# A change to a kernel

A Trainium2 kernel in Tile. Each change is traced through the code before it is run; then its result is given, and at the end why.

## The inputs

The reference program's inputs, by name, type and shape:

~~~text
L0_attn_u: float32 [2, 1024, 1024]
L0_attn_Lambda_ri: float32 [64, 2]
L0_attn_p_ri: float32 [64, 2]
L0_attn_q_ri: float32 [64, 2]
L0_attn_Vc_ri: float32 [64, 64, 2]
L0_attn_Ct_ri: float32 [1, 64, 2]
L0_attn_Bp: float32 [64, 1]
L0_attn_D: float32 [1]
L0_attn_log_step: float32 [1]
L0_ffn_gate_qweight: int32 [128, 2752]
L0_ffn_gate_scales: float32 [8, 2752]
L0_ffn_gate_qzeros: int32 [8, 344]
L0_ffn_gate_g_idx: int32 [1024]
L0_ffn_up_qweight: int32 [128, 2752]
L0_ffn_up_scales: float32 [8, 2752]
L0_ffn_up_qzeros: int32 [8, 344]
L0_ffn_up_g_idx: int32 [1024]
L0_ffn_down_qweight: int32 [344, 1024]
L0_ffn_down_scales: float32 [21, 1024]
L0_ffn_down_qzeros: int32 [21, 128]
L0_ffn_down_g_idx: int32 [2752]
~~~

## The kernel

This version passes the check below. Parts that the changes do not touch are left out, as marked.

~~~python
import math
from contextlib import ExitStack
import concourse.bass as bass
import concourse.tile as tile
from concourse import mybir
from concourse.masks import make_identity
from concourse._compat import with_exitstack
F32 = mybir.dt.float32
BF16 = mybir.dt.bfloat16
F16 = mybir.dt.float16
I32 = mybir.dt.int32
I8 = mybir.dt.int8
U8 = mybir.dt.uint8
U16 = mybir.dt.uint16
F32R = mybir.dt.float32r
AF = mybir.ActivationFunctionType
ALU = mybir.AluOpType
AX = mybir.AxisListType
ET = mybir.EngineType
PSUM = bass.MemoryType.PSUM
DRAM = bass.MemoryType.DRAM
P = 128
HID = 1024
INTER = 2752
TOK = 2048
TB = 512
NT = TB // P
NC = HID // P
NF = (INTER + P - 1) // P
GK = 8
GD = 21
TW = 6
WIDE = INTER // P
HALF = INTER - WIDE * P
WAVES = [list(range(3 * w, 3 * w + 3)) for w in range(5)] + [[15, 16], [17, 18], [19, 20]]
STEPS = [(w, g) for w in range(len(WAVES)) for g in range(GK)]
NH = HID // 512
EIGHT = 8.0
LIFT = 2.0**20
NST = 64
EPS = 1e-5
# ... lines 42 to 44 left out
ROUND = 12582912.0
def width(f):
    return min(P, INTER - f * P)
# ... lines 48 to 79 left out
):
# ... lines 81 to 83 left out
    const = ctx.enter_context(tc.tile_pool(name="const", bufs=1))
    small = ctx.enter_context(tc.tile_pool(name="small", bufs=2))
    xpool = ctx.enter_context(tc.tile_pool(name="x", bufs=10))
    xtpool = ctx.enter_context(tc.tile_pool(name="xT", bufs=1))
    hpool = ctx.enter_context(tc.tile_pool(name="h", bufs=2 * NF))
    wpool = ctx.enter_context(tc.tile_pool(name="w", bufs=5))
    bpool = ctx.enter_context(tc.tile_pool(name="bytes", bufs=6))
    qpool = ctx.enter_context(tc.tile_pool(name="q", bufs=4))
    gpool = ctx.enter_context(tc.tile_pool(name="g", bufs=3))
    hfpool = ctx.enter_context(tc.tile_pool(name="hf", bufs=3))
    ypool = ctx.enter_context(tc.tile_pool(name="y", bufs=4))
    ppool = ctx.enter_context(tc.tile_pool(name="ps", bufs=1, space=PSUM))
    dpool = ctx.enter_context(tc.tile_pool(name="dram", bufs=1, space=DRAM))
    turn_of = list(range(8))
    held = {}
    def bank(name, hold=False):
        i = next(i for i in turn_of if i not in held.values())
        turn_of.remove(i)
        turn_of.append(i)
        tile_ = ppool.tile([P, 512], F32, tag=f"bank{i}", name=name)
        if hold:
            held[id(tile_)] = i
        return tile_
    def acc(name):
        return bank(name, hold=True)
    def give_back(*tiles):
        for tile_ in tiles:
            i = held.pop(id(tile_))
            turn_of.remove(i)
            turn_of.append(i)
    def t4(name):
        return xpool.tile([P, HID], F32, tag="x", name=name)
    def t2(name, dt=F32):
        return hpool.tile([P, 512], dt, tag="h", name=name)
    ident = const.tile([P, P], F32, tag="ident", name="ident")
    make_identity(nc, ident)
    row_t = const.tile([P, 1], F32, tag="row", name="row_t")
    shift_t = const.tile([P, 1], I32, tag="shift", name="shift_t")
    def in_order_of_writing(f, *engines):
        start = len(nc.cur_bb.bb.instructions)
        got = f()
        written = list(nc.cur_bb.bb.instructions)
        for e in engines:
            last = next((i for i in reversed(written[:start]) if i.engine == e), None)
            for ins in written[start:]:
                if ins.engine == e:
                    if last is not None:
                        tc.add_manual_dep(
                            ins,
                            last.name,
                            mybir.DependencyInfo(
                                mybir.DependencyClass.NoSync, mybir.DependencyReason.DATA
                            ),
                            reason="order of writing",
                        )
                    last = ins
        return got
    x = {}
    ln = {}
    def load_x(b, src):
        x[b] = []
        for t in range(NT):
            xt = t4(f"x_{b}_{t}")
            nc.sync.dma_start(xt, src[t])
            x[b].append(xt)
    def rows_of(dram, b):
        return [dram[bass.ds(b * TB + t * P, P), :] for t in range(NT)]
    def moments(b, k):
        for _ in moments_by_tile(b, k):
            pass
    def moments_by_tile(b, k):
        name = f"{b}_{k}"
        stats = small.tile([P, NT, 2, 6], F32, tag="stats", name=f"stats_{name}")
        mv = small.tile([P, NT, 2], F32, tag="mv", name=f"mv_{name}")
        for t in range(NT):
            for i in range(2):
                nc.vector.bn_stats(stats[:, t, i, :], x[b][t][:, bass.ts(i, 512)])
            nc.vector.bn_aggr(mv[:, t, :], stats[:, t, :, :].rearrange("p a s -> p (a s)"))
            yield
        guess(b, k, mv)
    def guess(b, k, mv):
        name = f"{b}_{k}"
        ve = small.tile([P, NT], F32, tag="ve", name=f"ve_{name}")
        nc.vector.tensor_scalar(ve, mv[:, :, 1], EPS, None, ALU.add)
        r = small.tile([P, NT], F32, tag="r", name=f"r_{name}")
        half = small.tile([P, NT], I32, tag="half", name=f"half_{name}")
        nc.vector.tensor_scalar(half, ve.bitcast(I32), 1, None, ALU.logical_shift_right)
        nc.vector.tensor_scalar(
            r.bitcast(I32), half, -1.0, float(0x5F3759DF), ALU.mult, ALU.add
        )
        ln[b] = (mv, ve, r)
    def deviations(b, k, factor=1.0):
        mv, ve, r = ln.pop(b)
        e = small.tile([P, NT], F32, tag="e", name=f"e_{b}_{k}")
        for three in (3.0, 12.0, 768.0):
            nc.vector.tensor_tensor(e, r, r, ALU.mult)
            nc.vector.tensor_tensor(e, e, ve, ALU.mult)
            nc.vector.scalar_tensor_tensor(r, e, three, r, ALU.subtract, ALU.mult)
        nc.vector.tensor_scalar(r, r, -factor / 8192, None, ALU.mult)
        for t in range(NT):
            ln[b, t] = (mv[:, t, 0:1], r[:, t : t + 1], k)
        return r
    def normalized(b, t):
        m, r, k = ln[b, t]
        n = t4(f"xn_{b}_{k}_{t}")
        nc.vector.tensor_scalar(n, x[b][t], m, r, ALU.subtract, ALU.mult)
        return n
    def turned(n, name):
        ps = bank(name)
        for k in range(4):
            nc.tensor.transpose(ps[:, bass.ts(k, P)], n[:, bass.ts(k, P)], ident)
        return ps.rearrange("p (c t) -> p c t", c=4)
    pieces = {}
    def turn(b, t, n, half, by_pool=False):
        k = ln[b, t][2]
        if b not in pieces:
            pieces[b] = [
                xtpool.tile([P, NC, TB], dt, tag=f"xT{w}", name=f"xT{w}_{b}_{k}")
                for w, dt in (("h", F32R), ("l", F16))
            ]
        hi, lo = (a[:, 4 * half : 4 * half + 4, bass.ts(t, P)] for a in pieces[b])
        ps = turned(n, f"pt_{b}_{k}_{t}_{half}")
        if by_pool:
            both = gpool.tile([P, TB], F32, tag="g", name=f"turn_{b}_{k}_{t}_{half}")
            both = both.rearrange("p (c t) -> p c t", c=4)
            nc.scalar.copy(both, ps)
            nc.gpsimd.tensor_copy(hi, both)
            nc.gpsimd.tensor_tensor(lo, both, hi.bitcast(F32), ALU.subtract)
        else:
            nc.scalar.copy(hi, ps)
            nc.vector.tensor_tensor(lo, ps, hi.bitcast(F32), ALU.subtract)
    UNITS = 2 * WIDE + 1
    rat = const.tile([P, UNITS, GK], F32, tag="rat", name="rat")
    ratd = const.tile([P, NC, GD], F32, tag="ratd", name="ratd")
    s_gu = const.tile([P, UNITS, GK], F32, tag="s_gu", name="s_gu")
    s_dn = const.tile([P, NC, GD], F32, tag="s_dn", name="s_dn")
    z_dram = dpool.tile([2 * GK, INTER], I32, tag="z", name="z_dram")
    zd_dram = dpool.tile([GD, HID], I32, tag="zd", name="zd_dram")
    ok = const.tile([P, 8], F32, tag="ok", name="ok")
    flag = const.tile([1, 1], I32, tag="flag", name="flag")
    SEG = 8
    SEGD = 4
    def zero_words(which):
        if which:
            n = HID // 8 // SEGD
            z = t2("zq_1").bitcast(I32)[: GD * SEGD, :n]
            nc.sync.dma_start(z, down_qz.rearrange("g (s n) -> (g s) n", s=SEGD))
            return z
        n = INTER // 8 // SEG
        z = t2("zq_0").bitcast(I32)[:, :n]
        for i, src in enumerate((gate_qz, up_qz)):
            own = slice(GK * SEG * i, GK * SEG * (i + 1))
            nc.scalar.dma_start(z[own], src.rearrange("g (s n) -> (g s) n", s=SEG))
        return z
# ... lines 238 to 256 left out
    def zero_points(which, z):
        p, n = z.shape
        zi, tab = (t2(f"{a}_{which}").bitcast(I32)[:p, : 8 * n] for a in ("zi", "ztab"))
        unpacked_zeros(tab, z, zi)
        dst, seg = (zd_dram, SEGD) if which else (z_dram, SEG)
        nc.sync.dma_start(dst.rearrange("g (s n) -> (g s) n", s=seg), tab)
    def inverse(inv, s, name):
        sq = t2(f"sq_{name}")[:, : s.shape[1]]
        nc.vector.tensor_tensor(sq, s, s, ALU.mult)
        nc.vector.scalar_tensor_tensor(inv, sq, 2.0**-60, s, ALU.is_lt, ALU.add)
        nc.vector.reciprocal(inv, inv)
    def scale_rows(k0, k1, queue=nc.sync):
        n = k1 - k0
        row = t4(f"srow_{k0}") if n > 4 else t2(f"srow_{k0}")
        for m, src in enumerate((gate_s, up_s)):
            queue.dma_start(row[m * GK : (m + 1) * GK, : n * P], src[:, k0 * P : k1 * P])
        if k1 < WIDE:
            return row, None
        half = t2("srow_half")
        for m, src in enumerate((gate_s, up_s)):
            queue.dma_start(half[:GK, m * HALF : (m + 1) * HALF], src[:, WIDE * P :])
        return row, half
# ... lines 279 to 281 left out
        ps = bank(f"ps_s{k0}")
# ... lines 283 to 302 left out
        ps = bank("ps_d")
# ... lines 304 to 322 left out
    def in_range(s, col):
        n = s.shape[1]
        sq = t2(f"rs_{col}")[:, :n]
        nc.vector.tensor_tensor(sq, s, s, ALU.mult)
        for k, (op, lim) in enumerate(((ALU.is_ge, 2.0**-60), (ALU.is_le, 2.0**60))):
            t = t2(f"rg_{col}_{k}")[:, :n]
            nc.vector.tensor_scalar(t, sq, lim, None, op)
            nc.vector.tensor_reduce(ok[:, col + k : col + k + 1], t, AX.X, ALU.min)
    def in_order():
# ... lines 332 to 335 left out
        for dst, src, o in ((row_t, c_row, HID - 2), (shift_t.bitcast(F32), c_shift.bitcast(F32), HID - 1)):
            nc.sync.dma_start(ix[:, o : o + 1], src)
            nc.gpsimd.tensor_copy(dst, ix[:, o : o + 1])
        raw = ix.bitcast(I32)[:32, : 3 * P].rearrange("p (i k) -> p i k", i=3)
        nc.gpsimd.memset(raw, GD - 1)
        for i, src in enumerate((gate_idx, up_idx)):
            nc.sync.dma_start(raw[:GK, i, :], src.rearrange("(g k) -> g k", k=P))
        full = INTER // P
        nc.sync.dma_start(raw[:full, 2, :], down_idx[: full * P].rearrange("(g k) -> g k", k=P))
        nc.sync.dma_start(raw[full : full + 1, 2, : INTER - full * P], down_idx[full * P :].unsqueeze(0))
        f = t4("ixf")[:32, : 3 * P].rearrange("p (i k) -> p i k", i=3)
        nc.vector.tensor_copy(f, raw)
        nc.vector.tensor_scalar(f, f, float(GD - 1), None, ALU.min)
        want = small.tile([32, 1], F32, tag="want", name="want")
        nc.vector.tensor_scalar(want, row_t[:32], float(GD - 1), None, ALU.min)
        nc.vector.tensor_scalar(f, f, want, None, ALU.is_equal)
        nc.vector.tensor_reduce(
            ok[:GK, 4:5], f[:GK, 0:2].rearrange("p i k -> p (i k)"), AX.X, ALU.min
        )
        nc.vector.tensor_reduce(ok[: full + 1, 5:6], f[: full + 1, 2], AX.X, ALU.min)
        all_ok = small.tile([P, 1], F32, tag="all_ok", name="all_ok")
        nc.vector.tensor_reduce(all_ok, ok[:, 0:6], AX.X, ALU.min)
        ps = bank("ps_ok")
        nc.tensor.matmul(ps[:1, :1], all_ok, ok[:, 6:7], start=True, stop=True)
        nc.vector.tensor_scalar(flag, ps[:1, :1], P - 0.5, None, ALU.is_lt)
    def units(w):
        got = [2 * f + i for i in range(2) for f in WAVES[w]]
        return got + [2 * WIDE] * (w == len(WAVES) - 1)
    width_of = lambda w: len(units(w)) * P
    w_q = [
        dpool.tile([HID, width_of(w)], I8, tag=f"wq{w}", name=f"wq{w}") for w in range(len(WAVES))
    ]
    wd_q = [dpool.tile([INTER, 512], I8, tag=f"wdq{a}", name=f"wdq{a}") for a in range(NH)]
    def columns(w):
        f0, f1 = WAVES[w][0], WAVES[w][-1] + 1
        got = [(i, f0 * P, f1 * P) for i in range(2)]
        if w == len(WAVES) - 1:
            got += [(i, WIDE * P, INTER) for i in range(2)]
        o = 0
        for i, lo, hi in got:
            yield slice(o, o + hi - lo), i, lo, hi
            o += hi - lo
    first_tile = bpool.tile([P, width_of(0)], I8, tag="b", name="b_0_0")
    minus_128 = const.tile([P, 1], F32, tag="minus_128", name="minus_128")
    packed = {}
    NIBBLES = 0x78787878
    def fetch(w, queues=(nc.sync, nc.sync)):
        raw = t4(f"raw_{w}").bitcast(I32)[:, : width_of(w)]
        for own, i, lo, hi in columns(w):
            queues[i].dma_start(raw[:, own], (gate_qw, up_qw)[i][:, lo:hi])
        packed[w] = [raw, None]
    def fetch_zeros(w):
        z = t4(f"z_{w}").bitcast(I32)[:, : width_of(w)]
        for own, i, lo, hi in columns(w):
            src = z_dram[GK * i : GK * i + GK, lo:hi]
            nc.sync.dma_start(z[:, own], src.unsqueeze(1).to_broadcast([GK, 16, hi - lo]))
        packed[w][1] = z
    def first_zero_words():
        n = width_of(0) // 8
        z = t2("zq_first").bitcast(I32)[:, :n]
        for queue, (own, i, lo, hi) in zip((nc.sync, nc.scalar), columns(0)):
            own = slice(own.start // 8, own.stop // 8)
            src = (gate_qz, up_qz)[i][:, lo // 8 : hi // 8]
            wide = src.unsqueeze(1).to_broadcast([GK, 16, own.stop - own.start])
            queue.dma_start(z[:, own], wide)
        return z
    def first_split(zq):
        n = width_of(0)
        z, zi, even = (t4(f"{a}_w0").bitcast(I32)[:, :n] for a in ("z", "zi", "even"))
        raw = packed.pop(0)[0]
        unpacked_zeros(z, zq, zi)
        nc.vector.tensor_scalar(even, raw, 3, NIBBLES, ALU.logical_shift_left, ALU.bitwise_and)
        nc.vector.tensor_scalar(raw, raw, 1, NIBBLES, ALU.logical_shift_right, ALU.bitwise_and)
        for part in (even, raw):
            both = part.bitcast(U16)
            nc.vector.tensor_tensor(both, both, z.bitcast(U16), ALU.add)
        nc.vector.tensor_scalar(both, both, 0x8080, None, ALU.bitwise_xor)
        def rest():
            upper = even.bitcast(U16).rearrange("p (n k) -> p n k", k=2)[:, :, 1]
            nc.vector.tensor_scalar(upper, upper, 0x8080, None, ALU.bitwise_xor)
        def dequantize(j):
            q = qpool.tile([P, n], I8, tag="q", name=f"q_0_{j}")
            view = lambda a, dt: a.bitcast(dt).rearrange("p (n k) -> p k n", k=4)[:, j // 2, :]
            if j in (0, 2):
                nc.scalar.activation(q, view(even, U8), AF.Identity, bias=minus_128)
            else:
                nc.gpsimd.tensor_copy(q, view(raw if j % 2 else even, I8))
            nc.sync.dma_start(first_tile[j:P:8], q[: P // 8])
            nc.gpsimd.dma_start(w_q[0].rearrange("(r j) n -> j r n", j=8)[j], q)
        return rest, dequantize
    def signed_bytes(key, raw, even, z):
        nc.vector.tensor_scalar(even, raw, 3, NIBBLES, ALU.logical_shift_left, ALU.bitwise_and)
        yield
        nc.vector.tensor_scalar(raw, raw, 1, NIBBLES, ALU.logical_shift_right, ALU.bitwise_and)
        yield
        for part in (even, raw):
            both = part.bitcast(U16)
            nc.vector.tensor_tensor(both, both, z.bitcast(U16), ALU.add)
            yield
            nc.vector.tensor_scalar(both, both, 0x8080, None, ALU.bitwise_xor)
            yield
        view = lambda a: a.bitcast(I8).rearrange("p (n k) -> p k n", k=4)
        packed[key] = view(even), view(raw)
    def split(w):
        raw, z = packed[w]
        even = t4(f"even_{w}").bitcast(I32)[:, : width_of(w)]
        return signed_bytes(w, raw, even, z)
    def in_pieces(at, hooks_and_steps, pieces):
        held = {}
        def piece(last):
            def step():
                if not held:
                    held[0] = pieces()
                for _ in held[0]:
                    if not last:
                        break
            in_order_of_writing(step, ET.DVE)
        for i, (hooks, s) in enumerate(hooks_and_steps):
            last = i == len(hooks_and_steps) - 1
            at(hooks, s, lambda last=last: piece(last))
    def dequantize(w, j):
        q = qpool.tile([P, width_of(w)], I8, tag="q", name=f"q_{w}_{j}")
        nc.gpsimd.tensor_copy(q, packed[w][j % 2][:, j // 2, :])
        nc.sync.dma_start(w_q[w].rearrange("(r j) n -> j r n", j=8)[j], q)
        if j == 7:
            packed.pop(w)
    def fetch_down(a, rt):
        n = min(P, INTER // 8 - rt * P)
        cs = bass.ts(a, 512)
        both = t4(f"rawd_{a}_{rt}").bitcast(I32)[:n].rearrange("p (i n) -> p i n", i=2)
        nc.sync.dma_start(both[:, 0], down_qw[rt * P : rt * P + n, cs])
        z = t4(f"zd_{a}_{rt}").bitcast(I32)[:n, :512]
        g0 = 8 * rt
        full = min(8, GD - g0)
        src = zd_dram[g0 : g0 + full, cs]
        nc.sync.dma_start(z[: 16 * full], src.unsqueeze(1).to_broadcast([full, 16, 512]))
        if n > 16 * full:
            rest = n - 16 * full
            nc.sync.dma_start(z[16 * full :], zd_dram[GD - 1 : GD, cs].to_broadcast([rest, 512]))
        packed[a, rt] = (both, z)
    def split_down(a, rt):
        both, z = packed[a, rt]
        return signed_bytes((a, rt), both[:, 0], both[:, 1], z)
    def dequantize_down(a, rt, j):
        src = packed[a, rt][j % 2][:, j // 2, :]
        n = src.shape[0]
        q = qpool.tile([P, 512], I8, tag="q", name=f"qd_{a}_{rt}_{j}")[:n]
        nc.gpsimd.tensor_copy(q, src)
        rows = wd_q[a][8 * P * rt : 8 * P * rt + 8 * n]
        nc.sync.dma_start(rows.rearrange("(r j) n -> j r n", j=8)[j], q)
        if j == 7:
            packed.pop((a, rt))
    def first_weights(up, dn, at):
        for w in range(1, len(WAVES)):
            s0 = 8 * w - 12 if w != 2 else 7
            if w > 1:
                in_pieces(at, [(up, s0 - 1)], lambda w=w: split(w))
            else:
                both = lambda: [None for _ in split(1)]
                at(up, 0, lambda both=both: in_order_of_writing(both, *STARTING))
            if 1 < w < len(WAVES) - 1:
                both = lambda w=w: (fetch(w + 1), fetch_zeros(w + 1))
                at(up, s0, lambda both=both: in_order_of_writing(both, ET.SP))
            for j in range(8):
                s = s0 + j if w > 2 else j // 2 + s0 * (w - 1)
                at(up, s, lambda w=w, j=j: dequantize(w, j))
        s0 = len(STEPS) - 12
        when = lambda n: (up, s0 + n) if n < 12 else (dn, (5 * (n - 12)) // 6)
        for n in range(6 * 8):
            k, j = divmod(n, 8)
            a, rt = divmod(k, 3)
            if j == 0:
                at(*when(max(0, n - 7)), lambda a=a, rt=rt: fetch_down(a, rt))
                steps = [when(max(0, n - d)) for d in (4, 3, 3, 2, 1, 0)]
                in_pieces(at, steps, lambda a=a, rt=rt: split_down(a, rt))
            at(*when(n), lambda a=a, rt=rt, j=j: dequantize_down(a, rt, j))
    LOAD, MAKE = 4, 3
    queue = []
    for j in range(TOK // TB * 2):
        queue += [(j, "up", s) for s in range(len(STEPS))]
        queue += [(j, "down", d) for d in range(NH * NF)]
    loaded, made = {}, {}
    def load_bytes(i):
        j, stage, s = queue[i]
        if i == 0:
            loaded[i] = first_tile
            return
        if stage == "up":
            w, g = STEPS[s]
            loaded[i] = t = bpool.tile([P, width_of(w)], I8, tag="b", name=f"b_{j}_{s}")
            nc.sync.dma_start(t, w_q[w][bass.ts(g, P), :])
            return
        a, f = divmod(s, NF)
        loaded[i] = t = bpool.tile([P, 512], I8, tag="b", name=f"bd_{j}_{s}")
        m = width(f)
        for o in range(0, P, m):
            nc.sync.dma_start(t[o : o + m], wd_q[a][f * P : f * P + m, :])
    def make_weights(i):
        j, stage, s = queue[i]
        b = loaded.pop(i)
        made[i] = t = wpool.tile(list(b.shape), F32R, tag="w", name=f"w_{stage}_{j}_{s}")
        if j == 0 and stage == "up" and s > 2 and s % GK in (1, 2, 5):
            nc.scalar.copy(t, b)
        else:
            nc.gpsimd.tensor_copy(t, b)
    at_use = [0]
    def next_weights():
        i = at_use[0]
        at_use[0] += 1
        for k in range(LOAD) if i == 0 else ():
            load_bytes(k)
        for k in range(MAKE) if i == 0 else ():
            make_weights(k)
        if i + LOAD < len(queue):
            load_bytes(i + LOAD)
        if i + MAKE < len(queue):
            make_weights(i + MAKE)
        return made.pop(i)
    h = {}
    def scaled(on_act, dst, src, sc):
        if on_act:
            nc.scalar.activation(dst, src, AF.Copy, scale=sc)
        else:
            nc.vector.tensor_tensor(dst, src, sc.to_broadcast([P, TB]), ALU.mult)
    def gate_up(j, b, hooks):
        hi, lo = pieces[b]
        ps = {}
        for s, (wi, g) in enumerate(STEPS):
            w = next_weights()
            for hook in hooks.get(s, ()):
                hook()
            fs = WAVES[wi]
            n = len(fs)
            order = [(2 * f + i, i * n + u) for u, f in enumerate(fs) for i in range(2)]
            if wi == len(WAVES) - 1:
                order.append((2 * WIDE, 2 * n))
            early = len(order) // 2
            turns = [(k, pos, k == 1) for k in range(2) for pos in range(early)]
            turns += [(k, pos, k == 0) for k in (1, 0) for pos in range(early, len(order))]
            for k, pos, done in turns:
                unit, col = order[pos]
                if g == 0 and unit not in ps:
                    ps[unit] = acc(f"pg_{j}_{unit}")
                p = ps[unit]
                weights = w[:, bass.ts(col, P)]
                if k == 0:
                    weights = weights.bitcast(BF16).rearrange("p (n k) -> p k n", k=2)[:, 1, :]
                nc.tensor.matmul(
                    p,
                    weights,
                    (lo, hi)[k][:, g, :],
                    start=(g == 0 and not done),
                    stop=(g == GK - 1 and done),
# ... lines 589 to 606 left out
    def gated(j, f, pg, pu):
        g = gpool.tile([P, TB], F32, tag="g", name=f"g_{j}_{f}")
        nc.scalar.activation(g, pg, AF.Silu, scale=rat[:, 2 * f, GK - 1 :])
        hf = hfpool.tile([P, TB], F32, tag="hf", name=f"hf_{j}_{f}")
        last = rat[:, 2 * f + 1, GK - 1 :]
        nc.vector.scalar_tensor_tensor(hf, pu, last, g, ALU.mult, ALU.mult)
        hi = hpool.tile([P, TB], F32R, tag="h", name=f"hh_{j}_{f}")
        nc.gpsimd.tensor_copy(hi, hf)
        lo = hpool.tile([P, TB], F32R, tag="h", name=f"hl_{j}_{f}")
        nc.gpsimd.tensor_tensor(lo, hf, hi.bitcast(F32), ALU.subtract)
        h[f] = (hi, lo)
    def gated_half(j, p):
        last = rat[:, 2 * WIDE, GK - 1 :]
        low, high = slice(0, HALF), slice(HALF, P)
        g = gpool.tile([P, TB], F32, tag="g", name=f"g_{j}_half")
        nc.scalar.activation(g[high], p[low], AF.Silu, scale=last[low])
        hf = hfpool.tile([P, TB], F32, tag="hf", name=f"hf_{j}_half")
        nc.vector.scalar_tensor_tensor(hf[high], p[high], last[high], g[high], ALU.mult, ALU.mult)
        both = hpool.tile([P, TB], F32R, tag="h", name=f"hb_{j}")
        nc.vector.tensor_copy(both[high], hf[high])
        nc.vector.tensor_tensor(both[low], hf[high], both[high].bitcast(F32), ALU.subtract)
        h[WIDE] = (both,)
    yT = {}
    def down(j, b, hooks):
        steps = [(a, f) for a in range(NH) for f in range(NF)]
        for d, (a, f) in enumerate(steps):
# ... lines 633 to 637 left out
            for c in range(4):
                for k, part in enumerate(reversed(h[f])):
                    nc.tensor.matmul(
                        ps[c],
# ... lines 642 to 650 left out
                elif f == NF - 1:
                    y = ypool.tile([P, TB], F32, tag="y", name=f"y_{j}_{a}_{c}")
# ... lines 653 to 656 left out
    def back(b, a, t):
        ps = bank(f"pb_{b}_{a}_{t}")
        for c in range(4):
            nc.tensor.transpose(ps[:, bass.ts(c, P)], yT[a, c][:, bass.ts(t, P)], ident)
        part = x[b][t][:, bass.ts(a, 512)]
        nc.vector.tensor_tensor(part, part, ps, ALU.add)
    near = const.tile([P, 4, P], F32, tag="near", name="near")
    after = const.tile([P, 4, P], F32, tag="after", name="after")
    ahead = const.tile([P, 4, P], F32, tag="ahead", name="ahead")
    middle = const.tile([P, 2, P], F32, tag="middle", name="middle")
    k_dram = dpool.tile([1, P - 1 + HID], F32, tag="k", name="k_dram")
    s4 = {}
    def s4_poles():
# ... lines 670 to 672 left out
        def tiny(n=1, dt=F32):
            used[0] += n
            return free[:, used[0] - n : used[0]].bitcast(dt)
        vec = tiny(8).rearrange("p (v c) -> p v c", c=2)
        vcr = vc[:, 0:2, :].rearrange("p c m -> p (c m)")[:, : 2 * NST]
        for o in (0, NST):
            for i, src in enumerate((lam_ri, p_ri, q_ri, ct_ri[0])):
                nc.sync.dma_start(vec[o : o + NST, i, :], src)
            nc.sync.dma_start(vcr[o : o + NST, :], vc_ri.rearrange("n m c -> n (m c)"))
# ... lines 682 to 755 left out
        v = tiny(8).rearrange("p (k c) -> p k c", c=2)
        for j, val in enumerate((bv, vec[:, 1, :])):
            swap = tiny(2)
            nc.vector.tensor_copy(swap[:, 0:1], val[:, 1:2])
            nc.vector.tensor_scalar(swap[:, 1:2], val[:, 0:1], -1.0, None, ALU.mult)
            yield
            for i, src in enumerate((3, 2)):
                o = v[:, 2 * i + j, :]
                nc.vector.tensor_scalar(o, val, vec[:, src, 0:1], None, ALU.mult)
# ... lines 765 to 771 left out
    def s4_roots():
        work = t4("s4_work")
        used = [0]
        def tiny(n):
            used[0] += n
            return work[:, used[0] - n : used[0]]
# ... lines 778 to 783 left out
        ps = bank("s4_sums")
# ... lines 785 to 794 left out
        hc, hs = half[:, 0, :], half[:, 1, :]
        a = {k: sums[:, :, i] for i, k in enumerate(("00r", "00i", "01r", "01i", "10r", "10i", "11r", "11i"))}
        tmp = {}
        def op(o, l, r, f):
            if o not in tmp:
                tmp[o] = tiny(NC)
            nc.gpsimd.tensor_tensor(tmp[o], l, r, f)
            return tmp[o]
        mul, add, sub = ALU.mult, ALU.add, ALU.subtract
        yield
        yield
# ... lines 806 to 826 left out
        se = tiny(16).rearrange("p (i r) -> p i r", i=2)
        for i, (x0, x1, f) in enumerate(((fr, fi, sub), (fi, fr, add))):
            yield
            nc.gpsimd.tensor_tensor(m0, ec, wide(x0), mul)
# ... lines 831 to 836 left out
    def s4_response():
# ... lines 838 to 853 left out
        nc.gpsimd.tensor_tensor(m0, m0, m1, ALU.add)
        nc.gpsimd.tensor_tensor(m2, m2, m3, ALU.subtract)
        yield
        ps = bank("s4_k")
        for i, part in enumerate((m0, m2)):
            table = tables[i].rearrange("p (a r) -> p r a", r=8)[:, 0, :]
            nc.tensor.matmul(ps[:, :8], table, part, start=(i == 0), stop=(i == 1))
# ... lines 861 to 866 left out
    def s4_toeplitz():
# ... lines 868 to 880 left out
        for i in range(NH):
# ... lines 882 to 886 left out
            if i:
                nc.vector.tensor_copy(dst, ps)
            else:
                nc.scalar.copy(dst, ps)
        blocks = whole.rearrange("p (d m) -> p d m", d=NC)
        yield
        nc.gpsimd.tensor_copy(near[:, 0:3], blocks[:, 0:3])
        nc.gpsimd.tensor_copy(near[:, 3], blocks[:, 4])
        for dst, d in ((after, 3), (ahead, 1)):
            yield
            own = dst[:, 0:3]
            nc.gpsimd.tensor_tensor(own, blocks[:, d : d + 5 : 2], blocks[:, 2:7:2], ALU.subtract)
            yield
            nc.gpsimd.tensor_tensor(dst[:, 3], dst[:, 2], dst[:, 1], ALU.subtract)
            nc.gpsimd.tensor_tensor(dst[:, 2], dst[:, 0], dst[:, 1], ALU.subtract)
        for i in range(2):
            src = blocks[:, 2 + 4 * i]
            nc.gpsimd.tensor_tensor(middle[:, i], src, blocks[:, 4], ALU.subtract)
    def s4_tables():
        yield from s4_poles()
        yield
        yield from s4_roots()
        yield
        yield from s4_response()
        yield
        yield from s4_toeplitz()
    S4_PIECES = 63
    def convolve(b, t, s, name):
        sums = ypool.tile([P, TB], F32, tag="y", name=f"sums_{name}")
        sums = sums.rearrange("p (c t) -> p c t", c=4)
        quad = ypool.tile([P, TB], F32, tag="y", name=f"quad_{name}")
# ... lines 918 to 921 left out
        def product(dst, lhsT, rhs, start=False, stop=False):
            nc.tensor.matmul(dst, lhsT, rhs, start=start, stop=stop, skip_group_check=True)
        for o in range(2):
# ... lines 925 to 934 left out
            product(flat[:, 2], mine[:, 1], ahead[:, 0], stop=(o == 0))
            both = bank(f"pb_{name}_{o}")
            if o == 0:
                product(both[:, :P], sums[:, 0], near[:, 2], start=True, stop=True)
            else:
                for y in range(2):
                    product(flat[:, 2 * y + 1], s[:, 2 - 2 * y], after[:, 2 + y])
                    product(flat[:, 2 * y], s[:, 3 - 2 * y], ahead[:, 2 + y], stop=(y == 1))
                twice = both.rearrange("p (y m) -> p y m", y=4)
                product(twice[:, 0], sums[:, 1], middle[:, 0], start=True)
                product(twice[:, 1], sums[:, 0], middle[:, 1])
# ... lines 946 to 953 left out
            if o == 0:
                part = part[:, 1]
                add = both[:, :P].unsqueeze(1).to_broadcast([P, 2, P])
                nc.vector.tensor_tensor(part, part, add, ALU.add)
            else:
                add = twice[:, 0:2].unsqueeze(2).to_broadcast([P, 2, 2, P])
                nc.vector.tensor_tensor(part, part, add, ALU.add)
                add = twice[:, 2:4].unsqueeze(1).to_broadcast([P, 2, 2, P])
                nc.vector.tensor_tensor(part, part, add, ALU.add)
    def turn_whole(n, name):
        s = t4(name).rearrange("p (c t) -> p c t", c=NC)
        for half in range(2):
            ps = turned(n[:, bass.ts(half, 512)], f"{name}_{half}")
            dst = s[:, 4 * half : 4 * half + 4, :]
            if half:
                nc.vector.tensor_copy(dst, ps)
            else:
                nc.scalar.copy(dst, ps)
        return s
    def general():
        w_f = [
            dpool.tile([P, 2, NC, width(f)], F32, tag=f"wf{f}", name=f"wf{f}") for f in range(NF)
        ]
        wd_f = [dpool.tile([width(f), HID], F32, tag=f"wdf{f}", name=f"wdf{f}") for f in range(NF)]
        def one_hot(dst, idx_dram, n, groups, packed, name):
            raw = t4(f"ix_{name}")
            i = raw[:, :n].bitcast(I32)
            nc.sync.dma_start(i, idx_dram.partition_broadcast(P))
            f = t4(f"if_{name}")[:, :n]
            nc.vector.tensor_copy(f, i)
            neg = raw[:, :n]
            nc.vector.tensor_scalar(neg, f, 0.0, float(groups), ALU.is_lt, ALU.mult)
            nc.vector.tensor_tensor(f, f, neg, ALU.add)
            nc.vector.tensor_scalar(f, f, 0.0, float(groups - 1), ALU.max, ALU.min)
            if packed:
                f = f.rearrange("p (r j) -> p j r", j=NC)
                dst = dst.rearrange("p (j r) -> p j r", j=NC)
            nc.vector.tensor_scalar(dst, f, row_t, None, ALU.is_equal)
        def gather_table(dst, s_dram, z_dram, groups, n, name):
# ... lines 993 to 1006 left out
            for k in range(1, 3):
                for lo in range(k, 3):
                    rows = slice(32 * lo, 32 * lo + 32)
                    nc.vector.tensor_tensor(s[rows, :], s[rows, :], dst[rows, :], ALU.subtract)
                    nc.vector.tensor_copy(dst[rows, :], s[rows, :])
        def table(s_dram, z_dram, groups, n, name):
            tab = t2(f"tab_{name}").bitcast(BF16)
            gather_table(tab[:, :n], s_dram, z_dram, groups, n, name)
            return tab
        def weights(part, lhsT_of, rhs_of, n, parts, name):
            view = lambda ps: ps[: part.shape[0], : n * parts]
            for what, rows, op in (("z", slice(96, P), ALU.subtract), ("s", slice(0, 96), ALU.mult)):
                ps = bank(f"p{what}_{name}")
                for k in range(parts):
# ... lines 1021 to 1027 left out
                    )
                src = part.bitcast(I32) if what == "z" else part
                nc.vector.tensor_tensor(part, src, view(ps), op)
        oh = []
        for i, ix in enumerate((gate_idx, up_idx)):
            o = t2(f"oh_{i}").bitcast(BF16)
            one_hot(o, ix, HID, GK, True, f"{i}")
            oh.append(o)
        for f in range(NF):
            m = width(f)
            if f % TW == 0:
                c0 = f * P
                n = min(TW * P, INTER - c0)
                tabs = [
                    table(sc[:, c0 : c0 + n], qz[:, c0 // 8 : (c0 + n) // 8], GK, n, f"{f}_{i}")
                    for i, (sc, qz) in enumerate(((gate_s, gate_qz), (up_s, up_qz)))
                ]
            col = (f % TW) * P
            for i, src in enumerate((gate_qw, up_qw)):
                qw = t2(f"qw_{f}_{i}").bitcast(I32)[:, :m]
                nc.sync.dma_start(qw, src[:, f * P : f * P + m])
# ... lines 1049 to 1096 left out
        def packed_rows(n, t, xt, name):
            for half in range(2):
                ps = bank(f"{name}_{t}_{half}")
                for k in range(4):
                    src = n.rearrange("p (r j) -> p j r", j=NC)[:, 4 * half + k, :]
                    nc.tensor.transpose(ps[:, bass.ts(k, P)], src, ident)
                for k in range(4):
                    nc.vector.tensor_copy(xt[4 * half + k][:, bass.ts(t, P)], ps[:, bass.ts(k, P)])
        def feed_forward(b, k):
# ... lines 1106 to 1111 left out
            for f in range(NF):
# ... lines 1113 to 1126 left out
                g = gpool.tile([P, TB], F32, tag="g", name=f"gf_{b}_{k}_{f}")
# ... lines 1128 to 1148 left out
        for _ in s4_tables():
            pass
        for b in range(TOK // TB):
            load_x(b, rows_of(u, b))
            feed_forward(b, 1)
# ... lines 1154 to 1159 left out
            feed_forward(b, 3)
            for t, dst in enumerate(rows_of(out, b)):
                nc.sync.dma_start(dst, x[b][t])
            x.pop(b)
    x_dram = [dpool.tile([P, HID], F32, tag=f"xs{t}", name=f"xs{t}") for t in range(TOK // P)]
    saved = lambda b: x_dram[b * NT : (b + 1) * NT]
    JOBS = [(0, 1), (1, 1), (0, 3), (1, 3), (2, 1), (3, 1), (2, 3), (3, 3)]
    def fast():
        for j, (b, k) in enumerate(JOBS):
            prev = JOBS[j - 1] if j else None
            after = JOBS[j + 1] if j + 1 < len(JOBS) else None
            up, dn = {}, {}
            def at(hooks, s, f):
                hooks.setdefault(s, []).append(f)
            if prev:
# ... lines 1175 to 1177 left out
                if pk == 1:
                    late = 34 if j == 1 else 0
                    at(up, 4, lambda: moments(pb, 2))
                    at(up, 5, lambda: deviations(pb, 2))
                    s4x, s4n = {}, {}
                    def norm(t):
                        s4n[t] = normalized(pb, t)
                    def swap(t):
                        s4x[t] = turn_whole(s4n.pop(t), f"st_{pb}_{t}")
                    parts = {}
                    def conv(t):
                        parts[t] = convolve(pb, t, s4x.pop(t), f"{pb}_{t}")
                        next(parts[t])
                    for t in range(NT):
                        at(up, late + 8 + 4 * t, lambda t=t: norm(t))
                        at(up, late + 10 + 4 * t, lambda t=t: swap(t))
                        at(up, late + 12 + 4 * t, lambda t=t: conv(t))
                        at(up, late + 13 + 4 * t, lambda t=t: next(parts[t], None))
                    at(up, late + 27, lambda: moments(pb, 3))
                    at(up, late + 28, lambda: deviations(pb, 3, LIFT))
                    def save():
                        for t, dst in enumerate(saved(pb)):
                            nc.sync.dma_start(dst, x[pb][t])
                    at(up, late + 28, save)
                else:
                    def store():
                        for t, dst in enumerate(rows_of(out, pb)):
                            nc.sync.dma_start(dst, x[pb][t])
                        x.pop(pb)
                    at(up, 4, store)
            if j == 0:
                rows = {3: srow_next}
                for first_use, s, k0, k1 in ((5, 0, 3, 9), (14, 6, 9, 15), (30, 11, 15, WIDE)):
                    if k0 > 3:
                        load = lambda k0=k0, k1=k1: rows.update({k0: scale_rows(k0, k1)})
                        at(up, s, lambda load=load: in_order_of_writing(load, ET.SP))
                    at(up, first_use, lambda k0=k0, k1=k1: scales(k0, k1, rows.pop(k0)))
                at(up, 40, scales_down)
                zeros = lambda: zero_points(1, zeros_down)
                at(up, 12, lambda: in_order_of_writing(zeros, ET.DVE, ET.SP))
                for c in range(2, NC):
                    more = lambda c=c: rows_by_chunk(c)
                    at(up, c - 2, lambda more=more: in_order_of_writing(more, *STARTING))
                first_weights(up, dn, at)
            if j == 1:
                tables = s4_tables()
                for i in range(S4_PIECES):
                    piece = lambda: in_order_of_writing(lambda: next(tables, None), ET.DVE)
                    at(up, 1 + 42 * i // S4_PIECES, piece)
            if j == 2:
                at(up, 30, in_order)
            if after:
                ab, ak = after
                if ak == 1:
                    at(up, 55 if j == 0 else 6, lambda: load_x(ab, rows_of(u, ab)))
                    if j == 0:
                        steps = [(dn, d) for d in range(3, 8)]
                        in_pieces(at, steps, lambda: moments_by_tile(ab, 1))
                        newton = lambda: deviations(ab, 1, LIFT)
                        at(dn, 8, lambda: in_order_of_writing(newton, ET.DVE))
                    else:
                        both = lambda: moments(ab, 1)
                        at(up, 44, lambda: in_order_of_writing(both, ET.DVE))
                        at(up, 45, lambda: deviations(ab, 1, LIFT))
                an = {}
                pool = j == 0
                def anorm(t):
                    an[t] = normalized(ab, t)
                o = 9 if j == 0 else 0
                for t in range(NT):
                    at(dn, o + 1 + 4 * t, lambda t=t: anorm(t))
                    at(dn, o + 2 + 4 * t, lambda t=t: turn(ab, t, an[t][:, :512], 0, by_pool=pool))
                    at(dn, o + 4 + 4 * t, lambda t=t: turn(ab, t, an[t][:, 512:], 1, by_pool=pool))
            o, gap = (27, 3) if j == 0 else (21, 4)
            at(dn, o, lambda: load_x(b, rows_of(u, b) if k == 1 else saved(b)))
            for t in range(NT):
                at(dn, o + 5 + gap * t, lambda t=t: back(b, 0, t))
            gate_up(j, b, up)
            down(j, b, dn)
        b = JOBS[-1][0]
        for t, dst in enumerate(rows_of(out, b)):
            back(b, 1, t)
            nc.sync.dma_start(dst, x[b][t])
    STARTING = ET.Activation, ET.DVE, ET.SP
    first = {}
    def first_moments(between):
        stats = small.tile([P, NT, 2, 6], F32, tag="stats", name="stats_0_1")
        mv = small.tile([P, NT, 2], F32, tag="mv", name="mv_0_1")
        scratch = t4("scratch")
        squares = small.tile([P, 2], F32, tag="squares", name="squares")
        for i, t in enumerate((1, 3)):
            mean = mv[:, t, 0:1]
            nc.scalar.activation(scratch, x[0][t], AF.Copy, scale=1.0 / HID, accum_out=mean)
            nc.scalar.activation(
                scratch, x[0][t], AF.Square, bias=mean, scale=-1.0, accum_out=squares[:, i : i + 1]
            )
        for t in (0, 2):
            for i in range(2):
                nc.vector.bn_stats(stats[:, t, i, :], x[0][t][:, bass.ts(i, 512)])
            nc.vector.bn_aggr(mv[:, t, :], stats[:, t, :, :].rearrange("p a s -> p (a s)"))
            between[t]()
        nc.vector.tensor_scalar(mv[:, 1:4:2, 1], squares, 1.0 / HID, None, ALU.mult)
        guess(0, 1, mv)
        return mv, scratch
    def first_rows(t, lo, hi):
        half = lo // 512
        if lo % 512 == 0:
            first[t, half] = t2(f"xn_0_1_{t}_{half}")
        n = first[t, half][:, lo - 512 * half : hi - 512 * half]
        m, r, _ = ln[0, t]
        src = first["x"][t][:, lo:hi]
        if t % 2 or half:
            nc.scalar.activation(n, src, AF.Identity, bias=first["bias"][:, t : t + 1], scale=r)
        else:
            nc.vector.tensor_scalar(n, src, m, r, ALU.subtract, ALU.mult)
    def first_turn(c):
        if c == 0:
            pieces[0] = [
                xtpool.tile([P, NC, TB], dt, tag=f"xT{w}", name=f"xT{w}_0_1")
                for w, dt in (("h", F32R), ("l", F16))
            ]
        hi, lo = (a[:, c, :] for a in pieces[0])
        ps = bank(f"pt_0_1_{c}")
        for t in range(NT):
            src = first[t, c // 4][:, bass.ts(c % 4, P)]
            nc.tensor.transpose(ps[:, bass.ts(t, P)], src, ident)
        nc.scalar.copy(hi, ps)
        nc.vector.tensor_tensor(lo, ps, hi.bitcast(F32), ALU.subtract)
    def rows_by_chunk(c):
        if c < 4:
            first_rows(2 * c - 4, 512, HID)
        first_turn(c)
    def keep_warm(n, src=None):
        ps = bank("warm")
        for k in range(n):
            nc.tensor.transpose(ps[:, :P], ident if src is None else src[:, :P], ident)
    def start():
        zq = first_zero_words()
        first["x"] = x[0] = [t4(f"x_0_{t}") for t in range(NT)]
        fetch(0, (nc.sync, nc.scalar))
        for t, src in enumerate(rows_of(u, 0)):
            (nc.sync, nc.scalar)[t % 2].dma_start(x[0][t], src)
        nc.gpsimd.memset(minus_128, -128.0)
        warm = small.tile([P, 1], F32, tag="warm", name="warm")
        nc.scalar.activation(warm, minus_128, AF.Silu)
        srow = scale_rows(0, 3)
        zeros = zero_words(0)
        zeros_down = zero_words(1)
        rest, dequantize_first = first_split(zq)
        for j in (1, 3, 5, 7):
            dequantize_first(j)
        mv, scratch = first_moments({0: rest, 2: lambda: zero_points(0, zeros)})
        for j in (4, 6, 0, 2):
            dequantize_first(j)
        fetch(1)
        rows_next = scale_rows(3, 9)
        keep_warm(18, scratch)
        bias = small.tile([P, NT], F32, tag="bias", name="bias")
        r = deviations(0, 1, LIFT)
        nc.vector.scalar_tensor_tensor(bias, mv[:, :, 0], -1.0, r, ALU.mult, ALU.mult)
        first["bias"] = bias
        for t in range(NT):
            first_rows(t, 0, P)
        first_turn(0)
        keep_warm(6)
        for t in range(NT):
            first_rows(t, P, 512)
        scales(0, 3, srow)
        first_turn(1)
        for t in (1, 3):
            first_rows(t, 512, HID)
        fetch_zeros(1)
        fetch(2)
        fetch_zeros(2)
        return rows_next, zeros_down
    srow_next, zeros_down = in_order_of_writing(start, *STARTING, ET.PE)
    x.pop(0)
    fast()
    x.clear()
    other = nc.values_load(flag)
    with tc.If(other > 0):
        general()
_INS = [
    "L0_attn_u",
    "L0_attn_Lambda_ri",
    "L0_attn_p_ri",
    "L0_attn_q_ri",
    "L0_attn_Vc_ri",
    "L0_attn_Ct_ri",
    "L0_attn_Bp",
    "L0_attn_D",
    "L0_attn_log_step",
    "L0_ffn_gate_qweight",
    "L0_ffn_gate_scales",
    "L0_ffn_gate_qzeros",
    "L0_ffn_gate_g_idx",
    "L0_ffn_up_qweight",
    "L0_ffn_up_scales",
    "L0_ffn_up_qzeros",
    "L0_ffn_up_g_idx",
    "L0_ffn_down_qweight",
    "L0_ffn_down_scales",
    "L0_ffn_down_qzeros",
    "L0_ffn_down_g_idx",
]
_OUTS = [((2, 1024, 1024), "float32")]
def _constants():
    import numpy as _np
    L = HID
# ... lines 1387 to 1406 left out
def kernel(**inputs):
# ... lines 1408 to 1416 left out
    for name, a in given.items():
        arrays[f"in_{name}_dram"] = a
        args.append(
            nc.dram_tensor(
# ... lines 1421 to 1423 left out
    for i, (shape, dtype) in enumerate(_OUTS):
        dt = _mybir.dt.from_np(_np.dtype(dtype))
        args.append(nc.dram_tensor(f"out_{i}_dram", shape, dt, kind="ExternalOutput").ap())
# ... lines 1427 to 1432 left out
~~~

## The check

Each version is built for the chip and then run in the instruction-level simulator with its race detector on. The run must end, and the outputs must be finite and agree with the reference within bounds. A version can fail by a data race, a semaphore race, a deadlock, NaN or inf, wrong values, a read of memory that it has not written, or a refusal by the build. The simulator fills memory that was never written with NaN and refuses most reads of bytes that still belong to an earlier tile. Tile gives a tile its slot at its first write; tiles of one tag take their slots in the order in which the code first writes them, while other ready work may be reordered; a deadlock over slots is found when the kernel is built. The race detector takes semaphore waits and drains, with what follows from them, as order. Queue order serves between TensorE's matmuls and transposes, except in the row-tile case below; on another engine it does not order a compute instruction's write after an earlier compute instruction's read, whatever the distance. It also counts as data races, when nothing orders them, two engines on one PSUM bank and 32-partition quadrant, reads included; two matmuls from different row tiles of one tiling mode into one bank and quadrant; and two Pool instructions in which different Q7 cores both read or both write the same 16 partitions, the cores being counted from each operand's start partition. A wait on an engine's compute instruction covers its earlier compute instructions. Most reads of SBUF or PSUM bytes last written under another tensor's name are refused, padding included.

## Change 1, to the kernel above

~~~diff
--- before.py
+++ after.py
@@ -424,6 +424,8 @@
             nc.gpsimd.dma_start(w_q[0].rearrange("(r j) n -> j r n", j=8)[j], q)
         return rest, dequantize
     def signed_bytes(key, raw, even, z):
+        view = lambda a: a.bitcast(I8).rearrange("p (n k) -> p k n", k=4)
+        packed[key] = view(even), view(raw)
         nc.vector.tensor_scalar(even, raw, 3, NIBBLES, ALU.logical_shift_left, ALU.bitwise_and)
         yield
         nc.vector.tensor_scalar(raw, raw, 1, NIBBLES, ALU.logical_shift_right, ALU.bitwise_and)
@@ -434,8 +436,6 @@
             yield
             nc.vector.tensor_scalar(both, both, 0x8080, None, ALU.bitwise_xor)
             yield
-        view = lambda a: a.bitcast(I8).rearrange("p (n k) -> p k n", k=4)
-        packed[key] = view(even), view(raw)
     def split(w):
         raw, z = packed[w]
         even = t4(f"even_{w}").bitcast(I32)[:, : width_of(w)]
@@ -487,18 +487,15 @@
             packed.pop((a, rt))
     def first_weights(up, dn, at):
         for w in range(1, len(WAVES)):
-            s0 = 8 * w - 12 if w != 2 else 7
-            if w > 1:
-                in_pieces(at, [(up, s0 - 1)], lambda w=w: split(w))
-            else:
-                both = lambda: [None for _ in split(1)]
-                at(up, 0, lambda both=both: in_order_of_writing(both, *STARTING))
+            late = w > 5
+            s0 = (8 * w - 8, 42 - 7 * (7 - w))[late]
+            in_pieces(at, [(up, s0 + d) for d in (0, 0, 1, 1, 2, 2)], lambda w=w: split(w))
             if 1 < w < len(WAVES) - 1:
                 both = lambda w=w: (fetch(w + 1), fetch_zeros(w + 1))
-                at(up, s0, lambda both=both: in_order_of_writing(both, ET.SP))
-            for j in range(8):
-                s = s0 + j if w > 2 else j // 2 + s0 * (w - 1)
-                at(up, s, lambda w=w, j=j: dequantize(w, j))
+                at(up, s0 + 1, lambda both=both: in_order_of_writing(both, ET.SP))
+            for i, k in enumerate((0, 2, 4, 6, 1, 3, 5, 7)):
+                s = s0 + 1 + (i if late else i // 3)
+                at(up, s, lambda w=w, k=k: dequantize(w, k))
         s0 = len(STEPS) - 12
         when = lambda n: (up, s0 + n) if n < 12 else (dn, (5 * (n - 12)) // 6)
         for n in range(6 * 8):
@@ -1301,8 +1298,14 @@
         for t in range(NT):
             src = first[t, c // 4][:, bass.ts(c % 4, P)]
             nc.tensor.transpose(ps[:, bass.ts(t, P)], src, ident)
-        nc.scalar.copy(hi, ps)
-        nc.vector.tensor_tensor(lo, ps, hi.bitcast(F32), ALU.subtract)
+        if c < 5:
+            nc.scalar.copy(hi, ps)
+            nc.vector.tensor_tensor(lo, ps, hi.bitcast(F32), ALU.subtract)
+        else:
+            both = gpool.tile([P, TB], F32, tag="g", name=f"turn_0_1_{c}")
+            nc.scalar.copy(both, ps)
+            nc.gpsimd.tensor_copy(hi, both)
+            nc.gpsimd.tensor_tensor(lo, both, hi.bitcast(F32), ALU.subtract)
     def rows_by_chunk(c):
         if c < 4:
             first_rows(2 * c - 4, 512, HID)
~~~

### Trace

1. The diff, in order.
 - `signed_bytes`: the `view` and `packed[key] = ...` lines move from after the last yield to before the first DVE instruction. They touch only the dictionary and views of `even` and `raw` (tag "x").
 - `first_weights`, waves 1 to 7: new `s0`. The split of every wave now runs in six pieces at s0+0,0,1,1,2,2, and the next fetch moves to s0+1. `dequantize` runs in the order 0,2,4,6,1,3,5,7 at new steps. This touches tags "x" (10 slots) and "q" (4), and the DRAM tiles `w_q[1..7]`.
 - `first_turn`: chunks 5 to 7 go PSUM, ACT copy into a "g" tile (3 slots), then two Pool instructions into `pieces[0]`.

2. Can the early assignment to `packed` disturb a reader? `split` does `raw, z = packed[w]` and then passes both as arguments. The generator body starts at the first `for _ in held[0]`, so z is already bound. `split_down` also unpacks first. `in_pieces` calls `pieces()` only once, since `held` stays filled. Keys w and (a, rt) are distinct. The overwrite loses nothing that is read later.

3. Which piece does what? The generator yields six times: even shift, raw shift, even add, even xor, raw add, raw xor. Five hooks that are not last break after one yield each, and the sixth runs the raw xor and exhausts the generator. So s0 holds both shifts, s0+1 finishes `even`, and s0+2 finishes `raw`. The even shift reads `raw` before the raw shift overwrites it, as it must.

4. Does any `dequantize` read a half before it is finished? Here the early `packed` makes a mistake silent, so the hook order decides. For waves 1 to 5, `i // 3` puts k=0,2,4 at s0+1, k=6,1,3 at s0+2 and k=5,7 at s0+3. `in_pieces` is called before the `at` for `dequantize`, and `at` appends, so pieces run first within a step. At s0+1 only even k are read, after the even xor. At s0+2 the odd k come after the raw xor. For waves 6 and 7, k=0,2,4,6 run at s0+1 to s0+4 and odd k from s0+5. The finished bytes precede every read in code order, and Tile makes the dependency.

5. `if j == 7: packed.pop(w)`: k=7 is last in the tuple and at the largest step, so no later `dequantize` finds the key missing.

6. Are `w_q[w]` rows all written before a load reads them? `gate_up` calls `next_weights()` before the hooks of step s, and that loads queue entry s+4. Wave w first appears at entry 8w, so it is loaded at step 8w-4.
 - w=1: s0=0, last write in step 3; load in step 4.
 - w=2: s0=8, last in 11; load in 12.
 - w=3: 19 against 20; w=4: 27 against 28.
 - w=5: s0=32, last in 35; load in 36.
 - w=6: s0=42-7=35, last at 35+1+7=43; load in 44.
 - w=7: s0=42, last in 50; load in 52.
 Each load follows all eight strided writes in code, so none reads unwritten rows. The margin is a single step for w=1 to 6.

7. Is each wave fetched before its split? Waves 1 and 2 are fetched with their zeros in `start`. For w=2 to 6 the fetch of w+1 is at s0+1: wave 3 at 9 (split 16), 4 at 17 (24), 5 at 25 (32), 6 at 33 (35), 7 at 36 (42). `fetch_zeros` fills `packed[w][1]` in the same hook. The splits find real z tiles.

8. Tag "x", ten slots: could the new overlap deadlock? After `start`, the live tiles are x_0_0, x_0_2, raw_1, z_1, raw_2, z_2, srow_3, seven in all. At step 0 `rows_by_chunk(2)` comes first and ends x_0_0's use, then even_1 is written: seven. At step 9: raw_2, z_2, even_2, srow_9, raw_3, z_3, six. At step 11 srow_15 enters and z_2 and even_2 are gone: raw_2, raw_3, z_3, srow_9, srow_15, five. Step 17: raw_3, z_3, even_3, raw_4, z_4, srow_15, six. Step 33: raw_5, z_5, even_5, raw_6, z_6, five. Step 35: raw_5 still has readers, plus raw_6, z_6, even_6, four. Step 36: raw_6, z_6, even_6, raw_7, z_7, five. Step 42: raw_6, raw_7, z_7, even_7, four. By 50 wave 7 is finished, before `fetch_down` at 52 and `load_x` at 55. The bodies of `scales` and `scales_down` are partly left out; at their steps 5, 14, 30 and 40 the other live tiles number 3 to 4 once the rows they consume are set aside.

9. Do the manual edges close a cycle? Pieces order DVE after the last DVE instruction written, and the fetch orders SP after the last SP one, namely the load just written in that step. That load, entry 13 at step 9, reads `w_q[1]`, whose q copies were written by step 3. Three `dequantize` calls in one step stay within q's four slots, and a fourth waits only on an earlier DMA. Every edge points backward in code. Wave 1's split used to be ordered on `STARTING`, yet its instructions are all DVE, so dropping ACT and SP loses nothing.

10. `first_turn`, c=5,6,7, hooks at steps 3,4,5. Legality: ACT reads PSUM; Pool reads `both` in SBUF and writes `hi` (F32R) and `lo` (F16) in SBUF. The Trainium skill's PSUM page forbids Pool any PSUM operand, and none is given. Shapes are [P,512] everywhere. It is the dtype pattern of `turn(..., by_pool=True)`, and ACT's fp32 copy keeps the value that `lo` needs.

11. Order and readers of those chunks: matmuls read `[:, g, :]` at step g, so chunk 5 written at step 3 serves step 5, and chunk 7 written at step 5 serves step 7. The Pool subtraction reads `hi` from the previous Pool instruction; both start at partition 0, so each core reads its own partitions, and the skill's GPSIMD warning concerns other cores' partitions. Tile tracks the pair anyway.

12. Tag "g": at most three `both` tiles by step 5, each free after its Pool subtraction. The `gated` call site is left out, but nothing those three tiles wait for is written later. Size [P,512] F32 equals the tag's existing tile, so SBUF does not grow. The bank is now read by ACT alone, one reader fewer.

13. Down weights: `split_down` uses the same generator with hooks at `when(n-4..n)`. For n=0 all six fall on step 52, after `fetch_down` and before `dequantize_down`, since `at` appends in that order. The earlier `packed` changes no read.

14. Weighing: no fault was met. The riskiest new access is the wave 6 load from `w_q[6]` at step 44, closed by `s = s0 + 1 + (i if late else i // 3)`, which puts the last write at 43. Next is `dequantize` at s0+1, closed by the pieces being appended first. The remaining doubt lies in the omitted `scales` bodies and slot use there. The forecast is a pass.

Verdict before the run: it passes the check (chance of passing: 90 in 100).

### Result

The version passed the check. It also gave the right result on a Trainium2 chip.

## Why change 1 passed

A near version read memory that it had not written, or went out of bounds:

~~~text
RuntimeError: Attempt to read data for DRAM tensor wq1_109 accessed memory that's partially uninitialized
~~~

From that version to this one:

~~~diff
--- before.py
+++ after.py
@@ -489,5 +489,5 @@
         for w in range(1, len(WAVES)):
             late = w > 5
-            s0 = (8 * w - 8, 43 - 7 * (7 - w))[late]
+            s0 = (8 * w - 8, 42 - 7 * (7 - w))[late]
             in_pieces(at, [(up, s0 + d) for d in (0, 0, 1, 1, 2, 2)], lambda w=w: split(w))
             if 1 < w < len(WAVES) - 1:
@@ -495,5 +495,5 @@
                 at(up, s0 + 1, lambda both=both: in_order_of_writing(both, ET.SP))
             for i, k in enumerate((0, 2, 4, 6, 1, 3, 5, 7)):
-                s = s0 + 1 + (i if late else i // 2)
+                s = s0 + 1 + (i if late else i // 3)
                 at(up, s, lambda w=w, k=k: dequantize(w, k))
         s0 = len(STEPS) - 12
~~~

The weakest place is the order of `w_q[w]` writes against byte loads. `next_weights()` runs `load_bytes(i + LOAD)` before the hooks of its step, so wave w is first loaded at step 8w-4. Each 128-row load needs all eight `dequantize` calls, because `rearrange("(r j) n -> j r n", j=8)[j]` scatters each one over every eighth row. The code thus decides it: all eight writes must be hooked by step 8w-5.

With `s0 = 8 * w - 8` and `i // 3`, the last pair, k=5 and 7, falls at s0+3: step 3 for w=1, 35 for w=5. With 42 in the late form, w=6 has s0=35 and ends at 43, before the load at 44.

The near version's `i // 2` puts k=5 and 7 at s0+4, which is step 4 for w=1, after that step's load of entry 8 has been written. Rows 5 and 7 of each eight are then unwritten, which fits "wq1_109 accessed memory that's partially uninitialized". The same lag holds for w=2 to 5. Its 43 gives w=6 s0=36 and a last write at 44, again after the load in that step. That part the message does not reach; alone it was not run.

The trace in hindsight. Step 6 decided it: it listed last write against first load for all seven waves and found the single-step margin that the near version loses. Step 8 has a false count: "the other live tiles number 3 to 4". Recounted at steps 5, 14, 30 and 40 they are 2, 3, 2 and 3, which does not alter its conclusion. Steps 8 and 12 rested partly on left-out lines, the `scales` bodies and the `gated` call site. The pass settles both doubts as to the build, since no slot deadlock arose. The chip run gave the right result too. Step 14 named the wave 6 load as riskiest; the near run's message names wave 1, which has the same one-step margin.

To carry over. When hooks that fill a DRAM tile are rescheduled, compute for every wave the last writing step and the first loading step, counting the load-ahead distance and whether the load is written before that step's hooks. A tie is then already a read of unwritten rows.
